# A change to a kernel

A Trainium2 kernel in Tile for eight cores. Each change is traced through the code before it is run; then its result is given, and at the end why.

## The inputs

From the reference program:

~~~python
kernel_name = 'mk_early_fusion_d1_tok_img1024_r4_20f143'
~~~

The reference program's inputs, by name, type and shape, before any split over the cores:

~~~text
x: bfloat16 [16, 256, 64, 2]
txt: bfloat16 [16, 128, 256]
L0_tok_log_dt: bfloat16 [256]
L0_tok_inv_A_real: bfloat16 [256, 64]
L0_tok_A_imag: bfloat16 [256, 64]
L0_tok_B_ri: bfloat16 [256, 64, 2]
L0_attn_rby: bfloat16 [3]
L0_attn_Wq: bfloat16 [256, 256]
L0_attn_bq: bfloat16 [256]
L0_attn_Wk: bfloat16 [256, 256]
L0_attn_bk: bfloat16 [256]
L0_attn_Wv: bfloat16 [256, 256]
L0_attn_bv: bfloat16 [256]
L0_attn_Wo: bfloat16 [256, 256]
L0_attn_bo: bfloat16 [256]
L0_attn_ln_gamma: bfloat16 [256]
L0_attn_ln_beta: bfloat16 [256]
L0_ffn_shared_up: bfloat16 [2, 128, 256]
L0_ffn_shared_down: bfloat16 [2, 256, 128]
L0_ffn_routed_up: bfloat16 [16, 128, 256]
L0_ffn_routed_down: bfloat16 [16, 256, 128]
L0_ffn_router_w: bfloat16 [16, 256]
~~~

## The kernel

This version passes the check below. Parts that the changes do not touch are left out, as marked.

~~~python
import math
from contextlib import nullcontext
import numpy as np
import concourse.bass as bass
import concourse.tile as tile
from concourse import mybir
from concourse.masks import make_identity
F32 = mybir.dt.float32
BF = mybir.dt.bfloat16
ACT = mybir.ActivationFunctionType
ALU = mybir.AluOpType
AX = mybir.AxisListType
ALL = ("core_a", "core_b", "hbm")
GROUPS = [list(range(8))]
S = 384
def input_shard_spec():
    return {
        "x": (None, ALL, None, None),
        "txt": (ALL, None, None),
        "L0_tok_log_dt": (ALL,),
        "L0_tok_inv_A_real": (ALL, None),
        "L0_tok_A_imag": (ALL, None),
        "L0_tok_B_ri": (ALL, None, None),
    }
def _pos_table():
    pos = np.zeros((128, 3), np.float64)
    p = np.arange(128)
    pos[:, 0] = 2 * p
    pos[:, 1] = 2 * p + 1
    pos[:, 2] = 256 + p
    i_even = np.arange(0, 256, 2, dtype=np.float64)
    den = np.power(10000.0, 2.0 * i_even / 256)
    t = pos[:, :, None] / den[None, None, :] / (2 * math.pi)
    return t.astype(np.float32)
MROW = np.zeros((128, 4), np.float32)
# ... lines 36 to 39 left out
def kernel(tc, ins, outs):
    nc = tc.nc
    out = outs[0]
    with (
        tc.sbuf_pool(name="const", bufs=1) as cp,
        tc.sbuf_pool(name="small", bufs=6) as sp,
        tc.psum_pool(name="ps", bufs=2) as pp,
    ):
        with tc.sbuf_pool(name="early", bufs=1) as ep:
            st = _early(tc, nc, ins, cp, ep, pp)
        with tc.sbuf_pool(name="work", bufs=2, reuse_waits="tile") as wp:
            _late(tc, nc, out, cp, sp, wp, pp, st)
def _early(tc, nc, ins, cp, ep, pp):
    V, A, G, T = nc.vector, nc.scalar, nc.gpsimd, nc.tensor
    def ps2(dtype=F32):
        if dtype == F32:
            return pp.tile([128, 2, 512], F32, tag="s", name="pss")
        return pp.tile([128, 2, 1024], BF, tag="s", name="psz")
    def psc(dtype=F32):
        if dtype == F32:
            return pp.tile([128, 512], F32, tag="c", name="psc")
        return pp.tile([128, 1024], BF, tag="c", name="psd")
    def ps(dtype=F32):
        if dtype == F32:
            return pp.tile([128, 512], F32, tag="a", name="psa")
        return pp.tile([128, 1024], BF, tag="a", name="psb")
    idb = cp.tile([128, 128], BF, name="idb")
    make_identity(nc, idb[:])
    prm = ep.tile([16, 2, 128], BF, name="prm")
    nc.sync.dma_start(out=prm[:, 0, :], in_=ins["L0_tok_inv_A_real"][:, :].rearrange("(g h) n -> g (h n)", h=2))
    ldt = ep.tile([16, 2], BF, name="ldt")
    nc.sync.dma_start(out=ldt[:], in_=ins["L0_tok_log_dt"][:].rearrange("(g h) -> g h", h=2))
    nc.sync.dma_start(out=prm[:, 1, :], in_=ins["L0_tok_A_imag"][:, :].rearrange("(g h) n -> g (h n)", h=2))
    bri = ep.tile([16, 128, 2], BF, name="bri")
    nc.sync.dma_start(out=bri[:], in_=ins["L0_tok_B_ri"][:, :, :].rearrange("(g h) n r -> g (h n) r", h=2))
    rby = cp.tile([128, 3], BF, name="rby")
    nc.sync.dma_start(out=rby[:], in_=ins["L0_attn_rby"][:].partition_broadcast(128))
    ctn = ep.tile([128, 4, 128], BF, name="ctn")
    nc.sync.dma_start(out=ctn[:], in_=ins["x"][:, :, :, :].rearrange("c (m f) n r -> (c m) f (n r)", f=4))
    t0 = ep.tile([128, 3, 128], F32, name="t0")
    post = nc.inline_tensor(_pos_table(), name="postab")
    nc.sync.dma_start(out=t0[:], in_=post[:, :, :])
    wrm = cp.tile([1, 2], F32, name="wrm")
# ... lines 83 to 85 left out
    for nm in ("Wq", "Wk", "Wv", "Wo"):
        w = ep.tile([128, 2, 256], BF, name="n" + nm)
        nc.sync.dma_start(out=w[:], in_=ins["L0_attn_" + nm][:, :].rearrange("(o p) i -> p o i", p=128))
        wn[nm] = w
    bqn = ep.tile([8, 32], BF, name="bqn")
    nc.sync.dma_start(out=bqn[:], in_=ins["L0_attn_bq"][:].rearrange("(o d) -> o d", o=8))
    msk = cp.tile([128, 4], F32, name="msk")
    mskd = nc.inline_tensor(MROW, name="mskd")
    nc.sync.dma_start(out=msk[:], in_=mskd[:, :])
    txt = cp.tile([128, 2, 256], BF, name="txt")
    nc.sync.dma_start(out=txt[:], in_=ins["txt"][:, :, :].rearrange("b p d -> p b d"))
    bc = {}
    for nm in ("bv", "bo", "ln_gamma", "ln_beta"):
        w = cp.tile([128, 256], BF, name="c" + nm)
        nc.sync.dma_start(out=w[:], in_=ins["L0_attn_" + nm][:].partition_broadcast(128))
        bc[nm] = w
    rwn = ep.tile([16, 256], BF, name="rwn")
    nc.sync.dma_start(out=rwn[:], in_=ins["L0_ffn_router_w"][:, :])
    wbuf = cp.tile([128, 9216], BF, name="wbuf")
# ... lines 105 to 113 left out
    scl = cp.tile([128, 8], F32, name="scl")
# ... lines 115 to 117 left out
    ang = ep.tile([128, 3, 256], F32, name="ang")
    pe = cp.tile([128, 3, 256], F32, name="pe")
    ldb = ep.tile([16, 2, 64], BF, name="ldb")
# ... lines 121 to 126 left out
    ex = ep.tile([128, 2, 16], F32, name="ex")
    A.activation(ex[:], pv[:, 0:2, :], ACT.Exp)
    B2 = ep.tile([128, 2, 16], F32, name="B2")
# ... lines 130 to 133 left out
    BIG = 12582912.0
    G.tensor_scalar(pe[:], ang[:], BIG, BIG, ALU.add, ALU.subtract)
    G.tensor_sub(ang[:], ang[:], pe[:])
    P = ep.tile([128, 2, 17, 16], F32, name="P")
    U = ep.tile([128, 2, 16], F32, name="U")
    sq = ep.tile([128, 2, 16], F32, name="sq")
# ... lines 140 to 155 left out
    ct = ep.tile([128, 16, 2, 16], BF, name="ct")
# ... lines 157 to 162 left out
    Yb = ep.tile([128, 16, 2, 2, 4, 16], BF, name="Yb")
    G1 = ep.tile([128, 4, 16], F32, name="G1")
    G2 = ep.tile([128, 4, 2, 16], F32, name="G2")
    def products(eng, a, t):
        if t == 0:
            in1 = G1[:, a, :].unsqueeze(2).unsqueeze(3).to_broadcast([128, 16, 2, 16])
        else:
            in1 = G2[:, a].rearrange("p r g -> p g r").unsqueeze(3).to_broadcast([128, 16, 2, 16])
        return eng.tensor_mul(Yb[:, :, t, :, a, :], ct[:], in1)
# ... lines 172 to 176 left out
    Pb = ep.tile([128, 2, 64, 16], BF, name="Pb")
    V.memset(Pb[:, 0, 0:1, :], 1.0)
    V.memset(Pb[:, 1, 0:1, :], 0.0)
    m1 = ep.tile([128, 2, 16, 16], F32, name="m1")
    m2 = ep.tile([128, 2, 16, 16], F32, name="m2")
    def level(k):
        n = 1 << k
        src = P[:, :, 1 : n + 1, :]
        zr = P[:, 0:1, n : n + 1, :].to_broadcast([128, 2, n, 16])
        zi = P[:, 1:2, n : n + 1, :].to_broadcast([128, 2, n, 16])
        V.tensor_mul(m1[:, :, 0:n, :], src, zr)
        V.tensor_mul(m2[:, :, 0:n, :], src, zi)
        dst = (P if n < 16 else Pb)[:, :, n + 1 : 2 * n + 1, :]
        V.tensor_sub(dst[:, 0], m1[:, 0, 0:n, :], m2[:, 1, 0:n, :])
        V.tensor_add(dst[:, 1], m1[:, 1, 0:n, :], m2[:, 0, 0:n, :])
# ... lines 192 to 194 left out
    pebo = cp.tile([128, 3, 256], F32, name="pebo")
    upT = cp.tile([128, 18, 2, 128], BF, name="upT")
    dnT = cp.tile([128, 18, 256], BF, name="dnT")
    def expert_weights(e0, eng=None):
        cpy = A.copy if eng is None else eng.tensor_copy
        for src, dst in ((upn, upT), (dnn, dnT)):
# ... lines 201 to 216 left out
    ZZ = ep.tile([128, 4, 2, 16], F32, name="ZZ")
    zt = ep.tile([128, 2, 3, 2, 16], F32, name="zt")
    def zsq(o, z):
        q = zt[:, 0, 0]
        V.tensor_mul(q, z, z)
        V.scalar_tensor_tensor(o[:, 1, :], z[:, 0, :], 2.0, z[:, 1, :], ALU.mult, ALU.mult)
        V.tensor_sub(o[:, 0, :], q[:, 0, :], q[:, 1, :])
    def zmul(o, z, w, n):
        a, b_ = zt[:, 0, 0:n], zt[:, 1, 0:n]
        V.tensor_mul(a, z, w[:, 0:1, :].unsqueeze(1).to_broadcast([128, n, 2, 16]))
        V.tensor_mul(b_, z, w[:, 1:2, :].unsqueeze(1).to_broadcast([128, n, 2, 16]))
        V.tensor_sub(o[0], a[:, :, 0, :], b_[:, :, 1, :])
        V.tensor_add(o[1], a[:, :, 1, :], b_[:, :, 0, :])
# ... lines 230 to 235 left out
    z32 = ep.tile([128, 2, 16], BF, name="z32")
    V.tensor_copy(z32[:], ZZ[:, 0])
    level(4)
    b1 = ep.tile([128, 2, 31, 16], BF, name="b1")
    b2 = ep.tile([128, 2, 31, 16], BF, name="b2")
# ... lines 241 to 250 left out
    Ks = [ep.tile([128, 16, 64], BF, name="Ks%d" % h) for h in range(2)]
# ... lines 252 to 285 left out
    hk = cp.tile([128, 2, 2, 256], BF, name="hk")
# ... lines 287 to 298 left out
    with tc.issue_after(last.ins):
        V.tensor_scalar(scl[:, 1:2], rby[:, 0:1], 0.1, 1.0, ALU.mult, ALU.add)
        V.tensor_scalar(scl[:, 4:5], rby[:, 1:2], 1e-6, 1e-5, ALU.mult, ALU.add)
        V.scalar_tensor_tensor(scl[:, 2:3], rby[:, 1:2], 0.05, scl[:, 1:2], ALU.mult, ALU.add)
        V.scalar_tensor_tensor(scl[:, 3:4], rby[:, 2:3], 0.05, scl[:, 1:2], ALU.mult, ALU.add)
        V.scalar_tensor_tensor(scl[:, 2:3], rby[:, 2:3], 0.15, scl[:, 2:3], ALU.mult, ALU.add)
        V.tensor_scalar(scl[:, 5:6], rby[:, 2:3], 0.1 * math.sin(2.0 * math.pi * 0.5), 1.0, ALU.mult, ALU.add)
        V.tensor_scalar(scl[:, 2:3], scl[:, 2:3], 0.25, None, ALU.mult)
    gam = cp.tile([128, 256], F32, name="gam")
    wT = {}
    for nm in ("Wk", "Wq"):
        w = cp.tile([128, 2, 16, 32], BF, name="t" + nm)
        if nm == "Wk":
            V.memset(w[:], 0.0)
        p = ps(BF)
        for o in range(2):
            for i in range(2):
                T.transpose(p[:, i * 256 + o * 128 : i * 256 + o * 128 + 128], wn[nm][:, o, i * 128 : i * 128 + 128], idb[:])
        for i in range(2):
            pv = p[:, i * 256 : i * 256 + 256].rearrange("p (h d) -> p h d", d=16)
            A.copy(w[:, i, :, 0:16], pv)
            if nm == "Wq":
                A.copy(w[:, i, :, 16:32], pv)
        wT[nm] = w
    for nm in ("Wv", "Wo"):
        w = cp.tile([128, 2, 256], BF, name="t" + nm)
        p = ps(BF)
        for o in range(2):
            for i in range(2):
                T.transpose(p[:, i * 256 + o * 128 : i * 256 + o * 128 + 128], wn[nm][:, o, i * 128 : i * 128 + 128], idb[:])
        A.copy(w[:].rearrange("p i o -> p (i o)"), p[:, 0:512])
        wT[nm] = w
    bq2 = ep.tile([8, 2, 2, 16], BF, name="bq2")
    G.tensor_copy(bq2[:], bqn[:].rearrange("o (h d) -> o h d", h=2).unsqueeze(2).to_broadcast([8, 2, 2, 16]))
    bcol = cp.tile([128, 4], F32, name="bcol")
    p = ps(BF)
    for u in range(2):
        T.transpose(p[64 * u : 64 * u + 64, 0:8], bq2[:].rearrange("o h r d -> o (h r d)"), idb[0:8, 0:8])
    for u in range(2):
        V.tensor_copy(bcol[64 * u : 64 * u + 64, :], p[64 * u : 64 * u + 64, u:8:2])
    onesb = cp.tile([128, 128], BF, name="onesb")
    V.memset(onesb[:], 1.0)
    hpw = cp.tile([128, 4], F32, name="hpw")
    G.memset(hpw[:, 0:3], -0.5)
    G.memset(hpw[:, 3:4], 0.5)
    wsq = ep.tile([128, 512], F32, name="wsq")
    wac = ep.tile([128, 1], F32, name="wac")
    wab = ep.tile([128, 1], BF, name="wab")
    cc1 = cp.tile([128, 1], F32, name="cc1")
    with tc.issue_after(ksq.ins):
        A.activation(wsq[:], wn["Wk"][:].rearrange("p o i -> p (o i)"), ACT.Square, accum_out=wac[:])
    V.tensor_scalar(wab[:], wac[:], 1.0 / 256.0, None, ALU.mult)
    p = ps()
    T.matmul(p[:, 0:1], lhsT=onesb[:], rhs=wab[:], start=True, stop=True)
    V.tensor_copy(cc1[:], p[:, 0:1])
    G.tensor_tensor(cc1[:], cc1[:], hpw[:, 3:4], ALU.pow)
    G.tensor_tensor(cc1[:], cc1[:], msk[:, 1:2], ALU.mult)
    rw = cp.tile([128, 2, 16], BF, name="rw")
    p = ps(BF)
    for i in range(2):
        T.transpose(p[:, 16 * i : 16 * i + 16], rwn[:, 128 * i : 128 * i + 128], idb[0:16, 0:16])
    V.tensor_copy(rw[:].rearrange("p i e -> p (i e)"), p[:, 0:32])
    return dict(
        txt=txt, hk=hk, pe=pe, pebo=pebo, bc=bc, scl=scl, gam=gam, wT=wT, bcol=bcol, cc1=cc1, rw=rw, upn=upn, dnn=dnn, wbuf=wbuf,
        idb=idb, onesb=onesb, hpw=hpw, msk=msk, ps=ps, ps2=ps2, psc=psc, upT=upT, dnT=dnT, ksv=ksv, last=last,
    )
def _late(tc, nc, out, cp, sp, wp, pp, st_):
    V, A, G, T = nc.vector, nc.scalar, nc.gpsimd, nc.tensor
    txt, hk, pe, pebo, bc, scl, gam, wT, bcol, cc1, rw, upn, dnn, wbuf, idb, onesb, hpw, msk, ps, ps2, psc, upT, dnT, ksv, last = (
        st_[k]
        for k in "txt hk pe pebo bc scl gam wT bcol cc1 rw upn dnn wbuf idb onesb hpw msk ps ps2 psc upT dnT ksv last".split()
    )
    QT = [cp.tile([128, 4, S], BF, name="QT%d" % b) for b in range(2)]
    KT = [cp.tile([128, 4, S], BF, name="KT%d" % b) for b in range(2)]
    Vp = [cp.tile([128, 3, 16, 17], BF, name="Vp%d" % b) for b in range(2)]
    xr = [cp.tile([128, 3, 256], F32, name="xr%d" % b) for b in range(2)]
    hb = [cp.tile([128, 3, 256], F32, name="hb%d" % b) for b in range(2)]
    h2 = [cp.tile([128, 3, 256], F32, name="h2%d" % b) for b in range(2)]
    xb1 = [cp.tile([128, 3, 256], BF, name="xb1%d" % b) for b in range(2)]
    xT2 = [cp.tile([128, 2, S], BF, name="xT2%d" % b) for b in range(2)]
    osb = [cp.tile([128, 3, 256], BF, name="osb%d" % b) for b in range(2)]
    gB = [cp.tile([128, 16, S], BF, name="gB%d" % b) for b in range(2)]
    gd = [nc.dram_tensor("gd%d" % b, [16, S], BF) for b in range(2)]
    sums = cp.tile([128, 2, 3, 16], F32, name="sums")
    for b in range(2):
        V.memset(Vp[b][:, :, :, 16:17], 1.0)
    def stats(src, eps, nm):
        st = sp.tile([128, 6], F32, name="st" + nm)
        mv = sp.tile([128, 2], F32, name="mv" + nm)
        rs = sp.tile([128, 1], F32, name="rs" + nm)
        V.bn_stats(st[:], src)
        V.bn_aggr(mv[:], st[:])
        G.tensor_scalar(rs[:], mv[:, 1:2], eps, None, ALU.add)
        pw = G.tensor_tensor(rs[:], rs[:], hpw[:, 0:1], ALU.pow)
        return mv, rs, pw
    xss = {}
    def ln1(jobs, gate=None):
        n = len(jobs)
        srcs = [txt[:, b, :] if t == 2 else hk[:, b, t, :] for b, t in jobs]
        st = sp.tile([128, 2, 6], F32, name="st1")
        mv = sp.tile([128, 2, 2], F32, name="mv1")
        rs = sp.tile([128, 2], F32, name="rs1")
        nm = sp.tile([128, 2], F32, name="nm1")
        for k in range(n):
            first = V.bn_stats(st[:, k, :], srcs[k])
        for k in range(n):
            V.bn_aggr(mv[:, k, :], st[:, k, :])
        G.tensor_scalar(rs[:, 0:n], mv[:, 0:n, 1], 1e-5, None, ALU.add)
        pw = G.tensor_tensor(rs[:, 0:n], rs[:, 0:n], hpw[:, 0:n], ALU.pow)
        split = jobs[-1] == (0, 1)
        if split:
            V.scalar_tensor_tensor(nm[:, 1:2], mv[:, 1, 0:1], -1.0, rs[:, 1:2], ALU.mult, ALU.mult)
        with tc.issue_after(gate.ins) if gate is not None else nullcontext():
            for k, (b, t) in enumerate(jobs):
                xs = sp.tile([128, 256], F32, name="xs")
                if split and k == 1:
                    A.activation(xs[:], srcs[k], ACT.Identity, scale=rs[:, k : k + 1], bias=nm[:, k : k + 1])
                else:
                    V.tensor_scalar(xs[:], srcs[k], mv[:, k, 0:1], rs[:, k : k + 1], ALU.subtract, ALU.mult)
                V.tensor_add(xb1[b][:, t, :], xs[:], pe[:, t, :])
                xss[b, t] = (xs, srcs[k])
        return first, pw
    def ln1_rest(b, t):
        xs, src = xss[b, t]
        G.tensor_add(xr[b][:, t, :], xs[:], pebo[:, t, :])
        G.tensor_add(hb[b][:, t, :], src, bc["ln_beta"][:])
    xme = []
    def qkv(b):
        if b == 1:
            yield
            yield
            yield
            yield
        xT = wp.tile([128, 2, S], BF, name="xT")
        xmb = wp.tile([128, 2], BF, name="xmb")
        xp = [ps(BF), ps(BF)]
        for t in (2, 0, 1):
            for i in range(2):
                T.transpose(xp[i][:, t * 128 : t * 128 + 128], xb1[b][:, t, i * 128 : i * 128 + 128], idb[:])
        if b == 0:
            A.copy(xT[:, 0, :], xp[0][:, 0:S])
        else:
            V.tensor_copy(xT[:, 0, :], xp[0][:, 0:S])
        V.tensor_copy(xT[:, 1, :], xp[1][:, 0:S])
        xmp = ps()
        for i in range(2):
            for k, t in enumerate((2, 0, 1)):
                T.matmul(
                    xmp[:, i : i + 1],
                    lhsT=xb1[b][:, t, i * 128 : i * 128 + 128],
                    rhs=onesb[:, 0:1],
                    start=(i == 0 and k == 0),
                    stop=(k == 2),
                    skip_group_check=True,
                )
        V.tensor_scalar(xmb[:], xmp[:, 0:2], -1.0 / S, None, ALU.mult)
        kbp = ps()
        for g in range(4):
            for i in range(2):
                T.matmul(
                    kbp[:, g : g + 1],
                    lhsT=wT["Wk"][:, i, 4 * g : 4 * g + 4, :].rearrange("p h d -> p (h d)"),
                    rhs=xmb[:, i : i + 1],
                    start=(g == 0 and i == 0),
                    stop=(i == 1),
                    skip_group_check=True,
                )
        kbs = wp.tile([128, 4], F32, name="kbs")
        V.tensor_scalar(kbs[:], kbp[:, 0:4], cc1[:], scl[:, 2:3], ALU.add, ALU.mult)
        def proj(nm, g, p):
            for i in range(2):
                T.matmul(
                    p,
                    lhsT=wT[nm][:, i, 4 * g : 4 * g + 4, :].rearrange("p h d -> p (h d)"),
                    rhs=xT[:, i, :],
                    start=(i == 0),
                    stop=(i == 1),
                )
        def qev(g, p):
            return V.tensor_scalar(QT[b][:, g, :], p, bcol[:, g : g + 1], msk[:, 0:1], ALU.add, ALU.max)
        if b == 0:
            for g in (0, 2):
                for k in range(2):
                    pq = ps2()[:, 0, 0:S] if g == 0 else ps()[:, 0:S]
                    proj("Wq", g + k, pq)
                    xme.append(qev(g + k, pq))
                    pk_ = psc()[:, 0:S]
                    proj("Wk", g + k, pk_)
                    if g == 0:
                        A.activation(KT[b][:, k, :], pk_, ACT.Identity, scale=scl[:, 2:3], bias=kbs[:, k : k + 1])
                    else:
                        V.tensor_scalar(KT[b][:, g + k, :], pk_, scl[:, 2:3], kbs[:, g + k : g + k + 1], ALU.mult, ALU.add)
                if g == 0:
                    yield
        else:
            for g in range(4):
                yield
                pk_ = ps()[:, 0:S]
                proj("Wk", g, pk_)
                V.tensor_scalar(KT[b][:, g, :], pk_, scl[:, 2:3], kbs[:, g : g + 1], ALU.mult, ALU.add)
                yield
                pq_ = ps()[:, 0:S]
                proj("Wq", g, pq_)
                qev(g, pq_)
        for t0, t1 in ((0, 2), (2, 3)):
            if b == 1:
                yield
            n = t1 - t0
            p = ps() if b == 1 else psc()
            for t in range(t0, t1):
                for i in range(2):
                    T.matmul(
                        p[:, (t - t0) * 256 : (t - t0) * 256 + 256],
                        lhsT=xT[:, i, t * 128 : t * 128 + 128],
                        rhs=wT["Wv"][:, i, :],
                        start=(t == t0 and i == 0),
                        stop=(i == 1),
                        skip_group_check=True,
                    )
            V.scalar_tensor_tensor(
                Vp[b][:, t0:t1, :, 0:16],
                p[:, 0 : n * 256].rearrange("p (t h d) -> p t h d", t=n, d=16),
                scl[:, 5:6],
                bc["bv"][:].rearrange("p (h d) -> p h d", d=16).unsqueeze(1).to_broadcast([128, n, 16, 16]),
                ALU.mult,
                ALU.add,
            )
    def true_max(b):
        V.tensor_scalar(KT[b][:], KT[b][:], msk[:, 2:3], msk[:, 3:4], ALU.mult, ALU.add)
        mx = wp.tile([128, 3, 16], F32, name="mx", bufs=1)
        for t in range(3):
            for hp in range(8):
                sp = ps2()
                for d in range(2):
                    h = hp * 2 + d
                    g, j = h // 4, h % 4
                    T.matmul(
                        sp[:, d, 0:S],
                        lhsT=QT[b][32 * j : 32 * j + 16, g, t * 128 : t * 128 + 128],
                        rhs=KT[b][32 * j : 32 * j + 16, g, :],
                        start=True,
                        stop=True,
                    )
                V.reduce_max(mx[:, t, 2 * hp : 2 * hp + 2], sp[:, :, 0:S], axis=AX.X)
        ng = wp.tile([128, 3, 16], BF, name="ng", bufs=1)
        V.tensor_copy(ng[:], mx[:])
        np_ = ps(BF)
        for t in range(3):
            T.transpose(np_[0:16, t * 128 : t * 128 + 128], ng[:, t, :], idb[:])
        ngT = wp.tile([16, S], BF, name="ngT", bufs=1)
        V.tensor_copy(ngT[:], np_[0:16, 0:S])
        for g in range(4):
            nc.sync.dma_start(out=QT[b][16:128:32, g, :], in_=ngT[4 * g : 4 * g + 4, :])
    def attn(b, exact=False, hooks=(), fill=iter(()), second=None):
        nr = 17 if exact else 32
        if exact:
            true_max(b)
        acc = {}
        def blocks(m, jp):
            for k in range(8):
                c, d = k // 2, k % 2
                g, t = divmod(4 * m + c, 3)
                yield c, d, g, 2 * jp + d, t
        def logits(q, m, jp):
            E = wp.tile([128, 2, 4, 128], BF, name="E", bufs=6)
            sp_ = ps2()
            for c, d, g, j, t in blocks(m, jp):
                T.matmul(
                    sp_[:, d, c * 128 : c * 128 + 128],
                    lhsT=KT[b][32 * j : 32 * j + nr, g, t * 128 : t * 128 + 128],
                    rhs=QT[b][32 * j : 32 * j + nr, g, q * 128 : q * 128 + 128],
                    start=True,
                    stop=True,
                    skip_group_check=True,
                )
            A.activation(E[:].rearrange("p d c k -> p d (c k)"), sp_[:], ACT.Exp)
            return E
        def values(q, m, jp, E):
            if m == 0 and jp == 0:
                acc[q] = psc()
            av = acc[q][:, 0:272].rearrange("p (h d) -> p h d", d=17)
            for c, d, g, j, t in blocks(m, jp):
                T.matmul(
                    av[:, 4 * g + j, :],
                    lhsT=E[:, d, c, :],
                    rhs=Vp[b][:, t, 4 * g + j, :],
                    start=(m == 0 and jp == 0 and c == 0 and d == 0),
                    stop=(t == 2),
                    skip_group_check=True,
                )
            if not exact:
                next(fill, None)
            if m == 2 and jp == 1:
                V.tensor_copy(sums[:, b, q, :], av[:, :, 16])
                rc = wp.tile([128, 16], F32, name="rc")
                V.reciprocal(rc[:], sums[:, b, q, :])
                O = wp.tile([128, 16, 16], BF, name="O")
                V.tensor_mul(O[:], av[:, :, 0:16], rc[:].unsqueeze(2).to_broadcast([128, 16, 16]))
                op = ps(BF)
                for u in range(2):
                    T.transpose(op[:, u * 128 : u * 128 + 128], O[:, 8 * u : 8 * u + 8, :].rearrange("p h d -> p (h d)"), idb[:])
                OT = wp.tile([128, 2, 128], BF, name="OT")
                V.tensor_copy(OT[:].rearrange("p u q -> p (u q)"), op[:, 0:256])
                post(b, q, OT)
        prev = None
        for q in range(3):
            for t in range(3):
                for hp in range(2):
                    E = logits(q, t, hp)
                    if second is not None and (q, t, hp) == (0, 0, 1):
                        second()
                    if prev is not None:
                        values(*prev)
                        if prev[1] == 2 and prev[2] == 1 and len(hooks) > prev[0]:
                            hooks[prev[0]]()
                    prev = (q, t, hp, E)
        values(*prev)
        if len(hooks) > 2:
            hooks[2]()
    def post(b, t, OT):
        p = ps()
        y = wp.tile([128, 256], F32, name="y", bufs=3)
        for i in range(2):
            T.matmul(p[:, 0:256], lhsT=OT[:, i, :], rhs=wT["Wo"][:, i, :], start=(i == 0), stop=(i == 1))
        V.tensor_add(y[:], p[:, 0:256], xr[b][:, t, :])
        mv, rs, _ = stats(y[:], scl[:, 4:5], "b")
        V.scalar_tensor_tensor(y[:], y[:], mv[:, 0:1], gam[:], ALU.subtract, ALU.mult)
        V.scalar_tensor_tensor(h2[b][:, t, :], y[:], rs[:], hb[b][:, t, :], ALU.mult, ALU.add)
        mv, rs, _ = stats(h2[b][:, t, :], 1e-5, "c")
        xc = wp.tile([128, 256], BF, name="xc")
        V.tensor_scalar(xc[:], h2[b][:, t, :], mv[:, 0:1], rs[:], ALU.subtract, ALU.mult)
        xp = ps(BF)
        for i in range(2):
            T.transpose(xp[:, i * 128 : i * 128 + 128], xc[:, i * 128 : i * 128 + 128], idb[:])
        V.tensor_copy(xT2[b][:, :, t * 128 : t * 128 + 128], xp[:, 0:256].rearrange("p (i q) -> p i q", i=2))
    def router(b, t0, t1):
        n = t1 - t0
        c0, c1 = t0 * 128, t1 * 128
        rp = ps()
        for t in range(n):
            for i in range(2):
                T.matmul(
                    rp[:, 16 * t : 16 * t + 16],
                    lhsT=xT2[b][:, i, c0 + t * 128 : c0 + t * 128 + 128],
                    rhs=rw[:, i, :],
                    start=(t == 0 and i == 0),
                    stop=(i == 1),
                    skip_group_check=True,
                )
        lg = wp.tile([128, 3, 20], F32, name="lg")
        V.memset(lg[:, :, 16:20], -3e38)
        V.tensor_copy(lg[:, 0:n, 0:16], rp[:, 0 : 16 * n].rearrange("p (t e) -> p t e", e=16))
        m8 = wp.tile([128, 3, 8], F32, name="m8")
        rep = wp.tile([128, 3, 20], F32, name="rep")
        ex = wp.tile([128, 3, 16], F32, name="ex")
        dn = wp.tile([128, 3, 16], F32, name="dn")
        rm = wp.tile([128, 3], F32, name="rm")
        gp = wp.tile([128, 3, 16], BF, name="gp")
        for t in range(n):
            V.max(m8[:, t, :], lg[:, t, 0:16])
        exn, dnn_ = ex[:, 0:n, :], dn[:, 0:n, :]
        V.tensor_sub(exn, lg[:, 0:n, 0:16], m8[:, 0:n, 0:1].to_broadcast([128, n, 16]))
        A.activation(exn, exn, ACT.Tanh, scale=0.5)
        V.memset(m8[:, 0:n, 4:8], -3e38)
        for t in range(n):
            V.match_replace(rep[:, t, :], m8[:, t, :], lg[:, t, :], 3e38)
        V.tensor_tensor(rep[:, 0:n, 0:16], rep[:, 0:n, 0:16], lg[:, 0:n, 0:16], ALU.not_equal)
        V.tensor_scalar(dnn_, exn, -1.0, 1.0, ALU.mult, ALU.add)
        V.reciprocal(dnn_, dnn_)
        V.scalar_tensor_tensor(exn, exn, 1.0, dnn_, ALU.add, ALU.mult)
        V.reduce_sum(rm[:, 0:n], exn, axis=AX.X)
        V.tensor_mul(exn, exn, rep[:, 0:n, 0:16])
        V.reciprocal(rm[:, 0:n], rm[:, 0:n])
        V.tensor_mul(gp[:, 0:n, :], exn, rm[:, 0:n].unsqueeze(2).to_broadcast([128, n, 16]))
        gtp = ps(BF)
        for t in range(n):
            T.transpose(gtp[0:16, t * 128 : t * 128 + 128], gp[:, t, :], idb[:])
        gT = wp.tile([16, S], BF, name="gT")
        V.tensor_copy(gT[:, c0:c1], gtp[0:16, 0 : n * 128])
        nc.sync.dma_start(out=gd[b][:, c0:c1], in_=gT[:, c0:c1])
        nc.sync.dma_start(out=gB[b][:, :, c0:c1], in_=gd[b][:, c0:c1].partition_broadcast(128))
    U = wbuf[:, 0:6912].rearrange("p (e f) -> p e f", f=S)
    def up0():
        for e in range(18):
            p = ps()
            for d in range(2):
                T.matmul(p[:, 0:S], lhsT=upT[:, e, d, :], rhs=xT2[0][:, d, :], start=(d == 0), stop=(d == 1))
            V.tensor_copy(U[:, e, :], p[:, 0:S])
            yield
    def moe0():
        fo = [psc(), psc()]
        for e in range(0, 18, 3):
            ac = wp.tile([128, 3, S], BF, name="ac0", bufs=3)
# ... lines 692 to 694 left out
            for i in range(3):
                for t in range(3):
                    T.matmul(
                        fo[t // 2][:, (t % 2) * 256 : (t % 2) * 256 + 256],
                        lhsT=ac[:, i, t * 128 : t * 128 + 128],
                        rhs=dnT[:, e + i, :],
                        start=(e == 0 and i == 0 and t % 2 == 0),
                        stop=(e + i == 17),
                        skip_group_check=True,
                    )
        for t in range(3):
            V.tensor_add(osb[0][:, t, :], fo[t // 2][:, (t % 2) * 256 : (t % 2) * 256 + 256], h2[0][:, t, :])
    def moe(b, t0, t1):
        n = (t1 - t0) * 128
        c0, c1 = t0 * 128, t1 * 128
        per = {384: 2, 256: 4, 128: 8}[n]
        fo = [psc() for _ in range((t1 - t0 + 1) // 2)]
        for e in range(0, 18, per):
            k = min(per, 18 - e)
            u = ps2()
            for i in range(k):
                if per == 2:
                    o = u[:, i, 0:S]
                else:
                    o = u[:].rearrange("p a f -> p (a f)")[:, i * n : i * n + n]
                for d in range(2):
                    T.matmul(o, lhsT=upT[:, e + i, d, :], rhs=xT2[b][:, d, c0:c1], start=(d == 0), stop=(d == 1), skip_group_check=True)
            ac = wp.tile([128, 1024], BF, name="ac", bufs=4)
            av = ac[:, 0 : k * n].rearrange("p (k c) -> p k c", c=n)
            if per == 2:
                A.activation(av, u[:, :, 0:S], ACT.Gelu)
            else:
                A.activation(ac[:, 0 : k * n], u[:].rearrange("p a f -> p (a f)")[:, 0 : k * n], ACT.Gelu)
            i0 = max(0, 2 - e)
            if i0 < k:
                V.tensor_mul(av[:, i0:k], av[:, i0:k], gB[b][:, e + i0 - 2 : e + k - 2, c0:c1])
            for i in range(k):
                for t in range(t1 - t0):
                    T.matmul(
                        fo[t // 2][:, (t % 2) * 256 : (t % 2) * 256 + 256],
                        lhsT=av[:, i, t * 128 : t * 128 + 128],
                        rhs=dnT[:, e + i, :],
                        start=(e == 0 and i == 0 and t % 2 == 0),
                        stop=(e + i == 17),
                        skip_group_check=True,
                    )
        for t in range(t1 - t0):
            V.tensor_add(osb[b][:, t0 + t, :], fo[t // 2][:, (t % 2) * 256 : (t % 2) * 256 + 256], h2[b][:, t0 + t, :])
    def send(b, t0=0, t1=3):
        n = t1 - t0
        ev = wp.tile([128, 8, n * 256], BF, name="ev%d" % n, bufs=1)
        with tc.collective(replica_groups=GROUPS, shared_outs=[ev[:]], sems=1) as cc:
            cc.remote_dma_broadcast_einops(
                ev[:], osb[b][:, t0:t1, :].rearrange("p t f -> p (t f)"), remote_sem=cc.sems[0], repeat="R p f -> S p R f"
            )
            cc.wait_inc(cc.sems[0], 16, acquire=[ev[:]])
        ov = out[:, :, :].rearrange("(R c) s d -> c s R d", c=2)
        for t in range(t0, t1):
            k = (t - t0) * 256
            dst = ov[b, 256:384] if t == 2 else ov[b, t:256:2]
            nc.sync.dma_start(out=dst, in_=ev[:, :, k : k + 256])
    def flags():
        ok = wp.tile([128, 96], F32, name="ok")
        cnt = wp.tile([128, 1], F32, name="cnt")
        cntb = wp.tile([128, 2], BF, name="cntb")
        call = cp.tile([128, 8, 2], BF, name="call")
        fl = cp.tile([1, 1], mybir.dt.int32, name="fl")
        fs = cp.tile([1, 1], F32, name="fs")
        sm = sums[:].rearrange("p b q h -> p (b q h)")
        V.memset(cntb[:], 0.0)
        V.tensor_scalar(ok[:], sm, 1e-25, None, ALU.is_ge)
        V.scalar_tensor_tensor(ok[:], sm, 1e32, ok[:], ALU.is_le, ALU.mult)
        V.reduce_sum(cnt[:], ok[:], axis=AX.X)
        V.tensor_copy(cntb[:, 0:1], cnt[:])
        with tc.collective(replica_groups=GROUPS, shared_outs=[call[:]], sems=1) as cc:
            cc.remote_dma_broadcast_einops(call[:], cntb[:], remote_sem=cc.sems[0], repeat="R p f -> S p R f")
            cc.wait_inc(cc.sems[0], 16, acquire=[call[:]])
        p = ps()
        T.matmul(p[0:1, 0:16], lhsT=onesb[:, 0:1], rhs=call[:].rearrange("p r f -> p (r f)"), start=True, stop=True)
        V.reduce_sum(fs[:], p[0:1, 0:16], axis=AX.X)
        V.tensor_scalar(fl[:], fs[:], 8.0 * 128.0 * 96.0 - 0.5, None, ALU.is_lt)
        return fl
    with tc.issue_after(last.ins):
        ln1(((0, 2), (1, 2)), gate=ksv)
    first, pw0 = ln1(((0, 0), (0, 1)))
    with tc.issue_after(pw0.ins):
        G.tensor_scalar(gam[:], bc["ln_gamma"][:], scl[:, 3:4], None, ALU.mult)
        G.tensor_add(pebo[:], pe[:], bc["bo"][:].unsqueeze(1).to_broadcast([128, 3, 256]))
    with tc.issue_after(first.ins):
        p = ps2()
        for k in range(12):
            T.matmul(
                p[:, k % 2, :], lhsT=idb[:], rhs=upT[:, 0:2].rearrange("p e i f -> p (e i f)"), start=True, stop=True, skip_group_check=True
            )
    rest0 = qkv(0)
    next(rest0)
    def second():
        for _ in rest0:
            pass
        with tc.issue_after(xme[3].ins):
            _, pw1 = ln1(((1, 0), (1, 1)))
        with tc.issue_after(pw1.ins):
            for b in range(2):
                for t in range(3):
                    ln1_rest(b, t)
    fill0 = qkv(1)
    attn(0, hooks=(lambda: None, lambda: None, lambda: router(0, 0, 3)), fill=fill0, second=second)
    for _ in fill0:
        pass
    attn(1, hooks=(lambda: None, lambda: router(1, 0, 2), lambda: router(1, 2, 3)))
    fl = flags()
    moe(0, 0, 3)
    send(0)
# ... lines 808 to 811 left out
    rv = nc.values_load(fl[0:1, 0:1], min_val=0, max_val=1)
    with tc.If(rv > 0):
        for b in range(2):
            attn(b, exact=True)
            router(b, 0, 3)
            moe(b, 0, 3)
            send(b)
~~~

## The check

Each version is built for the chip and then run in the instruction-level simulator with its race detector on. The run must end, and the outputs must be finite and agree with the reference within bounds. A version can fail by a data race, a semaphore race, a deadlock, NaN or inf, wrong values, a read of memory that it has not written, or a refusal by the build. The simulator fills memory that was never written with NaN and refuses most reads of bytes that still belong to an earlier tile. Tile gives a tile its slot at its first write; tiles of one tag take their slots in the order in which the code first writes them, while other ready work may be reordered; a deadlock over slots is found when the kernel is built. The race detector takes semaphore waits and drains, with what follows from them, as order. Queue order serves between TensorE's matmuls and transposes, except in the row-tile case below; on another engine it does not order a compute instruction's write after an earlier compute instruction's read, whatever the distance. It also counts as data races, when nothing orders them, two engines on one PSUM bank and 32-partition quadrant, reads included; two matmuls from different row tiles of one tiling mode into one bank and quadrant; and two Pool instructions in which different Q7 cores both read or both write the same 16 partitions, the cores being counted from each operand's start partition. A wait on an engine's compute instruction covers its earlier compute instructions. Most reads of SBUF or PSUM bytes last written under another tensor's name are refused, padding included.

## Change 1, to the kernel above

~~~diff
--- before.py
+++ after.py
@@ -392,7 +392,7 @@
         pw = G.tensor_tensor(rs[:], rs[:], hpw[:, 0:1], ALU.pow)
         return mv, rs, pw
     xss = {}
-    def ln1(jobs, gate=None):
+    def ln1(jobs):
         n = len(jobs)
         srcs = [txt[:, b, :] if t == 2 else hk[:, b, t, :] for b, t in jobs]
         st = sp.tile([128, 2, 6], F32, name="st1")
@@ -408,7 +408,7 @@
         split = jobs[-1] == (0, 1)
         if split:
             V.scalar_tensor_tensor(nm[:, 1:2], mv[:, 1, 0:1], -1.0, rs[:, 1:2], ALU.mult, ALU.mult)
-        with tc.issue_after(gate.ins) if gate is not None else nullcontext():
+        def apply():
             for k, (b, t) in enumerate(jobs):
                 xs = sp.tile([128, 256], F32, name="xs")
                 if split and k == 1:
@@ -417,18 +417,13 @@
                     V.tensor_scalar(xs[:], srcs[k], mv[:, k, 0:1], rs[:, k : k + 1], ALU.subtract, ALU.mult)
                 V.tensor_add(xb1[b][:, t, :], xs[:], pe[:, t, :])
                 xss[b, t] = (xs, srcs[k])
-        return first, pw
+        return first, pw, apply
     def ln1_rest(b, t):
         xs, src = xss[b, t]
         G.tensor_add(xr[b][:, t, :], xs[:], pebo[:, t, :])
         G.tensor_add(hb[b][:, t, :], src, bc["ln_beta"][:])
     xme = []
     def qkv(b):
-        if b == 1:
-            yield
-            yield
-            yield
-            yield
         xT = wp.tile([128, 2, S], BF, name="xT")
         xmb = wp.tile([128, 2], BF, name="xmb")
         xp = [ps(BF), ps(BF)]
@@ -476,35 +471,10 @@
                 )
         def qev(g, p):
             return V.tensor_scalar(QT[b][:, g, :], p, bcol[:, g : g + 1], msk[:, 0:1], ALU.add, ALU.max)
-        if b == 0:
-            for g in (0, 2):
-                for k in range(2):
-                    pq = ps2()[:, 0, 0:S] if g == 0 else ps()[:, 0:S]
-                    proj("Wq", g + k, pq)
-                    xme.append(qev(g + k, pq))
-                    pk_ = psc()[:, 0:S]
-                    proj("Wk", g + k, pk_)
-                    if g == 0:
-                        A.activation(KT[b][:, k, :], pk_, ACT.Identity, scale=scl[:, 2:3], bias=kbs[:, k : k + 1])
-                    else:
-                        V.tensor_scalar(KT[b][:, g + k, :], pk_, scl[:, 2:3], kbs[:, g + k : g + k + 1], ALU.mult, ALU.add)
-                if g == 0:
-                    yield
-        else:
-            for g in range(4):
-                yield
-                pk_ = ps()[:, 0:S]
-                proj("Wk", g, pk_)
-                V.tensor_scalar(KT[b][:, g, :], pk_, scl[:, 2:3], kbs[:, g : g + 1], ALU.mult, ALU.add)
-                yield
-                pq_ = ps()[:, 0:S]
-                proj("Wq", g, pq_)
-                qev(g, pq_)
-        for t0, t1 in ((0, 2), (2, 3)):
-            if b == 1:
-                yield
+        def kev(g, p):
+            V.tensor_scalar(KT[b][:, g, :], p, scl[:, 2:3], kbs[:, g : g + 1], ALU.mult, ALU.add)
+        def vpr(t0, t1, p):
             n = t1 - t0
-            p = ps() if b == 1 else psc()
             for t in range(t0, t1):
                 for i in range(2):
                     T.matmul(
@@ -515,7 +485,7 @@
                         stop=(i == 1),
                         skip_group_check=True,
                     )
-            V.scalar_tensor_tensor(
+            return V.scalar_tensor_tensor(
                 Vp[b][:, t0:t1, :, 0:16],
                 p[:, 0 : n * 256].rearrange("p (t h d) -> p t h d", t=n, d=16),
                 scl[:, 5:6],
@@ -523,6 +493,37 @@
                 ALU.mult,
                 ALU.add,
             )
+        if b == 0:
+            for g in range(2):
+                pq = ps2()[:, 0, 0:S]
+                proj("Wq", g, pq)
+                qev(g, pq)
+                pk_ = psc()[:, 0:S]
+                proj("Wk", g, pk_)
+                A.activation(KT[b][:, g, :], pk_, ACT.Identity, scale=scl[:, 2:3], bias=kbs[:, g : g + 1])
+            yield
+            pq, pk_, p01, p2 = ps(), psc(), psc(), ps()
+            proj("Wq", 2, pq[:, 0:S])
+            qev(2, pq[:, 0:S])
+            proj("Wk", 2, pk_[:, 0:S])
+            kev(2, pk_[:, 0:S])
+            vpr(0, 2, p01)
+            xme.append(vpr(2, 3, p2))
+            for nm, ev in (("Wq", qev), ("Wk", kev)):
+                p = ps()[:, 0:S]
+                proj(nm, 3, p)
+                ev(3, p)
+        else:
+            for g in range(4):
+                for nm, ev in (("Wk", kev), ("Wq", qev)):
+                    yield
+                    p = ps()[:, 0:S]
+                    proj(nm, g, p)
+                    ev(g, p)
+            for t0, t1 in ((0, 2), (2, 3)):
+                yield
+                vpr(t0, t1, ps())
+        yield
     def true_max(b):
         V.tensor_scalar(KT[b][:], KT[b][:], msk[:, 2:3], msk[:, 3:4], ALU.mult, ALU.add)
         mx = wp.tile([128, 3, 16], F32, name="mx", bufs=1)
@@ -549,73 +550,56 @@
         V.tensor_copy(ngT[:], np_[0:16, 0:S])
         for g in range(4):
             nc.sync.dma_start(out=QT[b][16:128:32, g, :], in_=ngT[4 * g : 4 * g + 4, :])
-    def attn(b, exact=False, hooks=(), fill=iter(()), second=None):
-        nr = 17 if exact else 32
-        if exact:
-            true_max(b)
-        acc = {}
-        def blocks(m, jp):
-            for k in range(8):
-                c, d = k // 2, k % 2
-                g, t = divmod(4 * m + c, 3)
-                yield c, d, g, 2 * jp + d, t
-        def logits(q, m, jp):
-            E = wp.tile([128, 2, 4, 128], BF, name="E", bufs=6)
-            sp_ = ps2()
-            for c, d, g, j, t in blocks(m, jp):
-                T.matmul(
-                    sp_[:, d, c * 128 : c * 128 + 128],
-                    lhsT=KT[b][32 * j : 32 * j + nr, g, t * 128 : t * 128 + 128],
-                    rhs=QT[b][32 * j : 32 * j + nr, g, q * 128 : q * 128 + 128],
-                    start=True,
-                    stop=True,
-                    skip_group_check=True,
-                )
-            A.activation(E[:].rearrange("p d c k -> p d (c k)"), sp_[:], ACT.Exp)
-            return E
-        def values(q, m, jp, E):
-            if m == 0 and jp == 0:
-                acc[q] = psc()
-            av = acc[q][:, 0:272].rearrange("p (h d) -> p h d", d=17)
-            for c, d, g, j, t in blocks(m, jp):
-                T.matmul(
-                    av[:, 4 * g + j, :],
-                    lhsT=E[:, d, c, :],
-                    rhs=Vp[b][:, t, 4 * g + j, :],
-                    start=(m == 0 and jp == 0 and c == 0 and d == 0),
-                    stop=(t == 2),
-                    skip_group_check=True,
-                )
-            if not exact:
-                next(fill, None)
-            if m == 2 and jp == 1:
-                V.tensor_copy(sums[:, b, q, :], av[:, :, 16])
-                rc = wp.tile([128, 16], F32, name="rc")
-                V.reciprocal(rc[:], sums[:, b, q, :])
-                O = wp.tile([128, 16, 16], BF, name="O")
-                V.tensor_mul(O[:], av[:, :, 0:16], rc[:].unsqueeze(2).to_broadcast([128, 16, 16]))
-                op = ps(BF)
-                for u in range(2):
-                    T.transpose(op[:, u * 128 : u * 128 + 128], O[:, 8 * u : 8 * u + 8, :].rearrange("p h d -> p (h d)"), idb[:])
-                OT = wp.tile([128, 2, 128], BF, name="OT")
-                V.tensor_copy(OT[:].rearrange("p u q -> p (u q)"), op[:, 0:256])
-                post(b, q, OT)
-        prev = None
-        for q in range(3):
-            for t in range(3):
-                for hp in range(2):
-                    E = logits(q, t, hp)
-                    if second is not None and (q, t, hp) == (0, 0, 1):
-                        second()
-                    if prev is not None:
-                        values(*prev)
-                        if prev[1] == 2 and prev[2] == 1 and len(hooks) > prev[0]:
-                            hooks[prev[0]]()
-                    prev = (q, t, hp, E)
-        values(*prev)
-        if len(hooks) > 2:
-            hooks[2]()
-    def post(b, t, OT):
+    acc = {}
+    def blocks(m, jp):
+        for k in range(8):
+            c, d = k // 2, k % 2
+            g, t = divmod(4 * m + c, 3)
+            yield c, d, g, 2 * jp + d, t
+    def logits(b, q, m, jp, nr=32):
+        E = wp.tile([128, 2, 4, 128], BF, name="E", bufs=6)
+        sp_ = ps2()
+        for c, d, g, j, t in blocks(m, jp):
+            T.matmul(
+                sp_[:, d, c * 128 : c * 128 + 128],
+                lhsT=KT[b][32 * j : 32 * j + nr, g, t * 128 : t * 128 + 128],
+                rhs=QT[b][32 * j : 32 * j + nr, g, q * 128 : q * 128 + 128],
+                start=True,
+                stop=True,
+                skip_group_check=True,
+            )
+        A.activation(E[:].rearrange("p d c k -> p d (c k)"), sp_[:], ACT.Exp)
+        return E
+    def values(b, q, m, jp, E):
+        if m == 0 and jp == 0:
+            acc[b, q] = psc()
+        av = acc[b, q][:, 0:272].rearrange("p (h d) -> p h d", d=17)
+        for c, d, g, j, t in blocks(m, jp):
+            T.matmul(
+                av[:, 4 * g + j, :],
+                lhsT=E[:, d, c, :],
+                rhs=Vp[b][:, t, 4 * g + j, :],
+                start=(m == 0 and jp == 0 and c == 0 and d == 0),
+                stop=(t == 2),
+                skip_group_check=True,
+            )
+    def warm(b, q):
+        for _ in range(3):
+            T.matmul(acc[b, q][:, 272:512], lhsT=idb[:], rhs=QT[0][:, 0, 0:240], start=False, stop=True, skip_group_check=True)
+    def finish(b, t):
+        av = acc[b, t][:, 0:272].rearrange("p (h d) -> p h d", d=17)
+        V.tensor_copy(sums[:, b, t, :], av[:, :, 16])
+        rc = wp.tile([128, 16], F32, name="rc")
+        V.reciprocal(rc[:], sums[:, b, t, :])
+        O = wp.tile([128, 16, 16], BF, name="O")
+        V.tensor_mul(O[:], av[:, :, 0:16], rc[:].unsqueeze(2).to_broadcast([128, 16, 16]))
+        yield
+        op = ps(BF)
+        for u in range(2):
+            T.transpose(op[:, u * 128 : u * 128 + 128], O[:, 8 * u : 8 * u + 8, :].rearrange("p h d -> p (h d)"), idb[:])
+        OT = wp.tile([128, 2, 128], BF, name="OT")
+        V.tensor_copy(OT[:].rearrange("p u q -> p (u q)"), op[:, 0:256])
+        yield
         p = ps()
         y = wp.tile([128, 256], F32, name="y", bufs=3)
         for i in range(2):
@@ -627,10 +611,50 @@
         mv, rs, _ = stats(h2[b][:, t, :], 1e-5, "c")
         xc = wp.tile([128, 256], BF, name="xc")
         V.tensor_scalar(xc[:], h2[b][:, t, :], mv[:, 0:1], rs[:], ALU.subtract, ALU.mult)
+        yield
         xp = ps(BF)
         for i in range(2):
             T.transpose(xp[:, i * 128 : i * 128 + 128], xc[:, i * 128 : i * 128 + 128], idb[:])
         V.tensor_copy(xT2[b][:, :, t * 128 : t * 128 + 128], xp[:, 0:256].rearrange("p (i q) -> p i q", i=2))
+        yield
+        if (b, t) in ((0, 2), (1, 1), (1, 2)):
+            router(b, {(0, 2): 0, (1, 1): 0, (1, 2): 2}[b, t], t + 1)
+    def attn_exact(b):
+        true_max(b)
+        for q in range(3):
+            for m in range(3):
+                for jp in range(2):
+                    values(b, q, m, jp, logits(b, q, m, jp, 17))
+            for _ in finish(b, q):
+                pass
+    def attn(second, fill):
+        units = [(b, q, m, jp) for b in range(2) for q in range(3) for m in range(3) for jp in range(2)]
+        plan = {}
+        prev = None
+        for n, u in enumerate(units + [None]):
+            if u is not None:
+                E = logits(*u)
+            if n == 1:
+                second()
+            if prev is not None:
+                values(*prev)
+            todo = plan.pop(n, [])
+            if prev is not None and prev[2:4] == (2, 1):
+                gen = finish(*prev[0:2])
+                next(gen)
+                if u is not None:
+                    for d in (1, 2, 6, 7):
+                        plan.setdefault(n + d, []).append(gen)
+                else:
+                    todo += sum((plan[k] for k in sorted(plan)), []) + [gen] * 4
+            for gen in todo:
+                next(gen, None)
+            if n >= 2 and u is not None and next(fill, 0) is None:
+                pass
+            elif n >= 2 and u is not None:
+                warm(*prev[0:2])
+            if u is not None:
+                prev = (*u, E)
     def router(b, t0, t1):
         n = t1 - t0
         c0, c1 = t0 * 128, t1 * 128
@@ -775,9 +799,13 @@
         V.tensor_scalar(fl[:], fs[:], 8.0 * 128.0 * 96.0 - 0.5, None, ALU.is_lt)
         return fl
     with tc.issue_after(last.ins):
-        ln1(((0, 2), (1, 2)), gate=ksv)
-    first, pw0 = ln1(((0, 0), (0, 1)))
-    with tc.issue_after(pw0.ins):
+        apply2 = ln1(((0, 2), (1, 2)))[2]
+    with tc.issue_after(ksv.ins):
+        apply2()
+    first, _, apply0 = ln1(((0, 0), (0, 1)))
+    apply0()
+    _, pw1, apply1 = ln1(((1, 0), (1, 1)))
+    with tc.issue_after(pw1.ins):
         G.tensor_scalar(gam[:], bc["ln_gamma"][:], scl[:, 3:4], None, ALU.mult)
         G.tensor_add(pebo[:], pe[:], bc["bo"][:].unsqueeze(1).to_broadcast([128, 3, 256]))
     with tc.issue_after(first.ins):
@@ -791,17 +819,12 @@
     def second():
         for _ in rest0:
             pass
-        with tc.issue_after(xme[3].ins):
-            _, pw1 = ln1(((1, 0), (1, 1)))
-        with tc.issue_after(pw1.ins):
+        with tc.issue_after(xme[0].ins):
+            apply1()
             for b in range(2):
                 for t in range(3):
                     ln1_rest(b, t)
-    fill0 = qkv(1)
-    attn(0, hooks=(lambda: None, lambda: None, lambda: router(0, 0, 3)), fill=fill0, second=second)
-    for _ in fill0:
-        pass
-    attn(1, hooks=(lambda: None, lambda: router(1, 0, 2), lambda: router(1, 2, 3)))
+    attn(second, qkv(1))
     fl = flags()
     moe(0, 0, 3)
     send(0)
@@ -812,7 +835,6 @@
     rv = nc.values_load(fl[0:1, 0:1], min_val=0, max_val=1)
     with tc.If(rv > 0):
         for b in range(2):
-            attn(b, exact=True)
-            router(b, 0, 3)
+            attn_exact(b)
             moe(b, 0, 3)
             send(b)
~~~

### Trace

**Step 1. The hunks in order.**
- `ln1` loses `gate`. The loop that writes `xs`, `xb1`, `xss` becomes `apply()`, and the return is `(first, pw, apply)`. Tags are st1, mv1, rs1, nm1, xs in `sp` (bufs=6).
- `qkv` loses its four leading yields for b=1. `kev` and `vpr` are split out, the b=0 body is reordered with `pq, pk_, p01, p2`, and a final `yield` is added.
- `attn` is dissolved into `logits`, `values`, `warm`, `finish`, `attn_exact` and one 36-unit `attn(second, fill)`. `warm` is new: matmuls into `acc[b, q][:, 272:512]`.
- `router` is called from `finish`.
- Call sites: the third `ln1` moves ahead of `qkv(0)`, `gam`/`pebo` are issued behind `pw1`, `apply1` behind `xme[0]`, and the exact branch uses `attn_exact`.

**Step 2. Are the `ln1` closures and slots sound?** Jobs are ((0,2),(1,2)), ((0,0),(0,1)) and ((1,0),(1,1)). Each call has its own `srcs, mv, rs, nm, split`. `nm[:, 1:2]` is written only when the last job is (0,1), and only that call reads it. st1/mv1/rs1 use 3 of 6 slots. xs takes exactly 6 tiles in the order apply2, apply0, apply1, all held until `ln1_rest`. A seventh xs is never asked for, so it closes. Every printed caller unpacks three items or takes `[2]`.

**Step 3. Do the issue edges form a cycle or hide a data edge?** `ksv` comes from `_early` and needs none of `xs`. `pw1` needs only bn results of `hk[:, 1]`. `gam` and `pebo` follow it on Pool and do not feed it. `xme[0]` is `vpr(2, 3, p2)`, which writes `Vp[0]`; `apply1` writes `xs` and `xb1[1]`, which share nothing with it. `gam`/`pebo` are still traced before their readers `finish` and `ln1_rest`. No cycle and no replaced data edge. The engine of `last` is in an omitted line, but the edge is ordering only.

**Step 4. `qkv(0)` and the first logits.** `next(rest0)` writes QT/KT g=0,1 and yields. Units 0 and 1 have m=0, so c=0..3 gives (g,t) = (0,0),(0,1),(0,2),(1,0): only g=0,1. `second()` runs at n=1 before `values(unit 0)`, and writes QT/KT g=2,3 and Vp. Unit 2 has m=1 with g=1,2, traced at n=2. Every read follows its write.

PSUM tags: "c" gets pk_ (g0), pk_ (g1), pk_ (g2), p01, then `acc[0,0]`. "a" gets pq, p2, then two `p`. Slots go by first write: pq is evicted by `qev` with no later need, p2 by `vpr`, and the next two `p` are each evicted at once. Two slots suffice, and no eviction waits on a later tile of its own tag.

**Step 5. Is the fill complete before b=1 needs it?** `next(fill, 0)` runs from n=2. Trip n=2 does the transposes, `xmb`, `kbs` and stops at the first yield. `xb1[1]` t=2 was written by apply2, t=0,1 by apply1 at n=1. n=3..10 run the eight projections, n=11 `vpr(0,2)`, n=12 `vpr(2,3)` up to the final yield. At n=13 the generator ends and returns 0, so `0 is None` is false and `warm` starts. Unit 18 is the first with b=1, traced at n=18. It closes with five units to spare.

**Step 6. The plan, by hand.** `prev[2:4] == (2, 1)` at n=6,12,18,24,30,36. `finish` has five segments: sums/O, OT, y/h2/xc, xT2, router.
- n=6: segment 1 at once, then the others at 7, 8, 12, 13.
- n=12: `todo` was popped as [gen00], giving xT2 for t=0. gen01 does segment 1; plan[13] = [gen00, gen01].
- n=18: gen02, with xT2 at 24 and `router(0, 0, 3)` at 25. By then xT2[0] t=0,1,2 exist (12, 18, 24).
- n=30: gen11 gets 31, 32, 36, 37.
- n=36: popped [gen11], then plan[37]=[gen11], then [gen12]*4. Order: xT2 t=1, `router(1,0,2)` (t=0 done at 30), OT, post, xT2 t=2, `router(1,2,3)`.

Nothing is dropped and no segment runs twice. `flags()` then sees all six `sums` slices.

**Step 7. Do held tiles block slots?** O is written at n and read at n+1, bufs 2. xc is written at n+2 and read at n+6; the next xc comes at n+8. E(n) is read at n+1 with 6 slots. `op`, `p` and `xp` are written and evicted inside one segment, so tag "a" never holds a tile over a yield. Each `acc` is first written at n=1,7,13,... and last used at n+5, with two slots in "c". No deadlock.

**Step 8. `warm`: legality and bounds.** idb is [128,128] bf16 in SBUF, and `QT[0][:, 0, 0:240]` is [128,240]. The output is 512−272=240 fp32 in the same 2 KiB bank. `qev` wrote all 128 partitions and 384 columns of QT[0] g=0. Values end at 16·17=272, so `av` is untouched.

**Step 9. `warm`: accumulate bits.** First use is n=13 with prev = unit 12, (0,2,0,0). `values` has just issued its `start=True` matmul over M=128. The Trainium skill's PSUM page says this clears the bits of the whole bank on every quadrant written, so the first warm overwrites 272:512 and the rest add finite data. `start=False` clears nothing, so partial sums in 0:272 survive. Nobody reads 272:512.

Could a ready warm overtake that `start=True` matmul, which waits on E? Its output columns are disjoint. The bank tracker acts per bank, and two TensorE instructions of one bank get queue order; that keeps trace order. This close leans on the tracker keeping that order, and is the least firm one.

**Step 10. `warm` against VectorE.** At n=18 `finish` reads `av` (copy, mul), then warm writes the same bank from TensorE. The Trainium skill's PSUM page calls any such overlap a collision. Both go through the same tile, and same-bank pairs of two engines are serialised, so the warm waits for the multiply. At n=36 `u` is None and no warm follows. Warm has K=128; the row-tiled logits write the "s" banks, so no row tiles share a bank.

**Step 11. Exact branch.** `logits(..., 17)` reads 17 rows, of which row 16 of QT is written by the DMA in `true_max` and row 16 of KT by its tensor_scalar. `acc[b, q]` is replaced by a fresh psc at m=0, jp=0. Draining `finish` gives router(0,0,3), or router(1,0,2) and router(1,2,3), before `moe`. gB is complete.

**Step 12. Weighing.** No tile grows, so space is unchanged. No fault was found. The riskiest new access is the `start=False` write of `warm` into a live accumulator bank, closed by `start=(m == 0 and jp == 0 and c == 0 and d == 0)` issued before it and by the disjoint range 272:512. The forecast is a pass.

Verdict before the run: it passes the check (chance of passing: 85 in 100).

### Result

The version passed the check.

## Why change 1 passed

A near version read memory that it had not written, or went out of bounds:

~~~text
concourse.bass_interp.WorkerFailure: Worker process crashed during simulation: 1 (exit code 1), 2 (exit code 1), 3 (exit code 1), 4 (exit code 1), 5 (exit code 1), 6 (exit code 1), 8 (exit code 1)
Worker 1 raised RuntimeError: Attempt to read data for sbuf tensor gB1_641 (id: 87) accessed memory that's uninitialized
(The other workers' errors are in this exception's `raised`, and on stderr.)
~~~

From that version to this one:

~~~diff
--- before.py
+++ after.py
@@ -647,5 +647,5 @@
                         plan.setdefault(n + d, []).append(gen)
                 else:
-                    todo = sum((plan[k] for k in sorted(plan)), []) + [gen] * 4
+                    todo += sum((plan[k] for k in sorted(plan)), []) + [gen] * 4
             for gen in todo:
                 next(gen, None)
~~~

The place most easily broken is the end of the schedule in `attn`. The step `finish(1, 1)` starts at n=30 and its generator is queued for 31, 32, 36 and 37. The loop ends at n=36, where `todo = plan.pop(n, [])` has already taken the entry for 36 out of `plan`, so only the 37 entry is left there. The line `todo += sum((plan[k] for k in sorted(plan)), []) + [gen] * 4` keeps the popped entry, so the generator gets both remaining steps: the `xT2` copy, then `router(1, 0, 2)`.

The near version wrote `todo = sum(...)`, which throws the popped entry away. The generator then gets one step, stops after `xT2`, and `router(1, 0, 2)` never runs. Only `router(1, 2, 3)` writes `gB[1]`, columns 256 to 383, so columns 0 to 255 stay unwritten. This fits the message, an uninitialised read of `gB1_641`; the reader is likely the `gB[b]` multiply in `moe`, though the call for b=1 is in left-out lines. The deciding rule, that the simulator refuses most reads of SBUF elements that were not written before, comes from the check and the message; the dropped step comes from the code. The near version's chip behaviour was not run.

The trace in hindsight. Step 6 decided it: it counted the popped `[gen11]` plus `plan[37]=[gen11]`, then `[gen12]*4`, and found `router(1,0,2)` reached. Step 12 ranked `warm` as the riskiest access, while the neighbouring run broke at the drain that step 6 had closed. Step 9 called its close on how a ready `warm` is ordered behind the `start=True` matmul the least firm one; the built program ran clean in the simulator. Step 3 rested on left-out lines for `ksv` and `last`, and step 11 took `gB` as complete for `moe`, whose call for b=1 in the normal path is not printed.

To carry over. When straight code becomes generators stepped from a plan, count each generator's steps to its end, above all at the final trip, where an entry already popped must be added to what is left in the plan.
